# A change to a kernel

A Trainium2 kernel in raw Bass. Each change is traced through the code before it is run; then its result is given, and at the end why.

## The inputs

From the reference program:

~~~python
kernel_name = 'mk_adaln_d1_jaxref_r8_897bd7'
~~~

The reference program's inputs, by name, type and shape:

~~~text
L0_attn_x: float32 [8, 1024, 128]
L0_attn_Wq: float32 [512, 128]
L0_attn_Wk: float32 [512, 128]
L0_attn_Wv: float32 [1024, 128]
L0_attn_Wg: float32 [1024, 128]
L0_attn_Wo: float32 [128, 1024]
L0_attn_gn_weight: float32 [1024]
L0_attn_gn_bias: float32 [1024]
L0_ffn_W_r: float32 [128, 128]
L0_ffn_W_k: float32 [128, 128]
L0_ffn_W_v: float32 [128, 128]
L0_ffn_mu_r: float32 [128]
L0_ffn_mu_k: float32 [128]
L0_c: float32 [8, 128]
L0_wmod: float32 [128, 768]
~~~

## The kernel

This version passes the check below. Parts that the changes do not touch are left out, as marked.

~~~python
from contextlib import ExitStack
import numpy as np
import concourse.bass as bass
from concourse import mybir
F32 = mybir.dt.float32
F32R = mybir.dt.float32r
ALU = mybir.AluOpType
ACT = mybir.ActivationFunctionType
AXIS = mybir.AxisListType
P = 128
B, T, C = 8, 1024, 128
H, D, V = 8, 64, 128
PAIRS = H // 2
HALF = P // 2
QUARTER = D // 4
GC = 4
NCHUNK = B * T // P
NGROUP = NCHUNK // GC
CB = T // P
GB = CB // GC
W = GC * P
EPS = 1e-5
MID = T // 2
EARLY = 5
NX, NHT, NQ, NN, NY, NS = 7, 4, 2, 2 * GC, 4, 3
RING = 5
HOLD = {'mod_cols': 3, 'mod_gates': 3, 'nT0': 0, 'nT1': -1, 'q': 3, 'k': 1, 'v': 0, 'kT': 1, 'S': 2, 'gate': 0, 'n': 2, 'r': 2, 'ffn_k': 2, 'ffn': 1}
LAST, PARTS = NGROUP - 1, 2
# ... lines 29 to 35 stand in the diff
    "ffn_out", "ffn_psum", "gate", "gate_psum", "gate_clips", "gate_rows", "gates0", "gates1", "gates_psum", "gates_stored",
    "gn_mu", "gn_rstd", "gn_scale", "gn_var", "h2T", "h2T_edge", "hT_hi", "hT_lo", "h_full", "kT", "k_act",
    "k_odd0", "k_odd1", "k_psum", "last_apply", "last_delta", "last_ffn_out", "last_ffn_psum", "last_h2T",
    "last_heads", "last_k_act", "last_k_psum", "last_mix_k", "last_mix_r", "last_mv", "last_n1T", "last_neg",
    "last_out", "last_product", "last_r_psum", "last_r_tanh", "last_relu", "last_residual", "last_rstd",
    "last_scaled", "last_shift", "last_stats", "last_var", "last_y", "ln_apply0", "ln_apply1", "ln_mv0",
# ... lines 42 to 48 stand in the diff
    "w_mod", "w_qk", "w_qk_hi", "w_qk_lo", "w_v", "w_v_centred", "w_v_hi", "w_partners_hi", "w_partners_lo", "w_v_lo", "wffn_v",
    "wo_gated", "x0", "x1", "x2", "x3", "x4", "x5", "x6", "y", "zero_column",
)
PARTNERS = [(n + QUARTER) % (2 * QUARTER) for n in range(2 * QUARTER)]
def constants():
    inv_freq = (np.float32(1.0) / np.float32(10000.0) ** (np.arange(0, D, 2, dtype=np.float32) / np.float32(D)))
    angle = (np.arange(T, dtype=np.float32)[:, None] * inv_freq.astype(np.float32)[None, :]).astype(np.float32)
    cos, sin = np.cos(angle), np.sin(angle)
    tables = np.stack([np.concatenate([cos, cos], 1), np.concatenate([-sin, sin], 1)])
    tables = tables.reshape(2, T, 2, 2, QUARTER).transpose(0, 1, 3, 2, 4).reshape(2, T, D)
    cosines, sines = (table.reshape(T, 2, 2, QUARTER)[:, :, 1, :] for table in tables)
    rotary_q = np.concatenate([tables, tables], 2).transpose(2, 0, 1)
    rotary_q[:, 1, :] = rotary_q[:, 1, :].reshape(-1, len(PARTNERS), T)[:, PARTNERS, :].reshape(P, T)
# ... lines 62 to 72 left out
def build(nc, x, xT, cT, w_mod, w_qkT, w_gT, w_vT, w_oT, norm_wb, w_ffnT, ffn_mu, const, const_q, out):
    with ExitStack() as ctx:
        def sb(name, shape, dt=F32):
            return ctx.enter_context(nc.sbuf_tensor(name, shape, dt))
# ... lines 77 to 87 left out
        ident = const_part(P)
# ... lines 89 to 104 left out
        gate_rows = sb("gate_rows", [B, 2 * C])
        gate_pos = sb("gate_pos", [B, 2 * C])
        mod_cols = sb("mod_cols", [P, 4, B])
        minus_half = sb("minus_half", [P, 1])
        eps = sb("eps", [P, 1])
        warm = sb("warm", [P, 1])
        v_mean = sb("v_mean", [P, H])
        ln_stats = sb("ln_stats", [P, 2, GC, 6])
        ln_mv = sb("ln_mv", [P, 2, GC, 2])
        ln_var = sb("ln_var", [P, 2, GC])
        ln_neg = sb("ln_neg", [P, 2, GC])
        ln_rows = sb("ln_rows", [P, 2, 2, GC])
# ... lines 117 to 122 stand in the diff
        rot_k = sb("rot_k", [P, 2, H, D])
        sin_k = sb("sin_k", [P, H, D])
        k_odd = sb("k_odd", [P, 2, PAIRS, D])
        kT = sb("kT", [P, PAIRS, P])
        turned = sb("turned", [P, W])
        swapped = sb("swapped", [P, W])
        qT = sb("qT", [P, NQ, PAIRS, W])
        S = sb("S", [P, NS, PAIRS, V])
        v = sb("v", [P, 2, 2, PAIRS, V])
        A = sb("A", [P, 2, PAIRS, HALF])
        gn_sum = sb("gn_sum", [P, 2, 2, PAIRS])
        gn_var = sb("gn_var", [P, 2, 2, PAIRS])
# ... lines 135 to 144 left out
        r_tanh = by(GC, mix_r[:, :])
# ... lines 146 to 154 left out
        written_rows = nc.dram_tensor("written_rows", (2, 2, W), F32, kind="Internal").ap()
# ... lines 156 to 158 left out
        sem = {}
# ... lines 160 to 164 left out
            def wait_ge(self, name, value):
                if value > self.at.get(name, 0):
                    self.at[name] = value
                    self.e.wait_ge(sem[name], value)
        bank_of = {}
# ... lines 170 to 173 left out
        def heads_of(i):
            return (by(PAIRS, out_bank[:, :]), by(PAIRS, bank_of["heads", i])) if i in SPARE else [o[:, :, :] for o in O]
        def banks_before(i):
            return max((j + 1 for j in range(i) if (j in SPARE) == (i in SPARE)), default=0)
        def due(t, every, many, first=0):
            return (t // every,) if t % every == 0 and first <= t // every < many else ()
# ... lines 180 to 183 left out
        def from_halves(pair, which, n):
            return pair[:, :, which * W // 2:(which + 1) * W // 2].rearrange("p h (n t) -> p h n t", n=n)
# ... lines 186 to 188 left out
            return (2 * CB - 1) * (i // CB) + 2 * (i % CB) + half
        def swapped_keys(i):
            return "k_odd%d" % (i % 2), 32 * (i // 2 + 1)
        def stored(g):
            return "out%d" % (g % NX), 16 * (g // NX + (PARTS if g == LAST else 1))
        def gated(n):
            return ("y", n + 1) if n < LAST * H else ("last_y", n - LAST * H + 1)
        def chunks_of(part):
            return slice(part * PJ, (part + 1) * PJ)
        def tokens_of(part, shift=0):
            return slice(part * PW + shift, (part + 1) * PW + shift)
        def outs(g):
# ... lines 201 to 207 stand in the diff
            return ("tables%d" % c, 16) if c < EARLY_TABLES else ("late_tables", 16 * (CB - EARLY_TABLES))
        def loaded(g):
            return "x%d" % (g % NX), 16 * (g // NX + 1)
        def with_partners(w):
            return w.rearrange("c (a n q) -> c a n q", n=2, q=QUARTER)
        steps = range(-62, NCHUNK + 5)
        block = ctx.enter_context(nc.Block())
        @block.tensor
        def _(e):
            at = Passed(e)
            def take_bank(what, *free, adjoining=1):
                ready = [n for n in range(RING + 1 - adjoining) if not held & set(range(n, n + adjoining))]
                first = min(ready, key=lambda n: sorted(taken[n:n + adjoining], reverse=True))
                for n in range(first, first + adjoining):
                    for name, value in released.get(n, ()):
                        at.wait_ge(name, value)
                    released[n] = free
                    taken[n] = max(takes) + HOLD.get(what[0], 0)
                    takes.append(max(takes) + 1)
                bank_of[what] = ring[:, first:first + adjoining, :] if adjoining > 1 else ring[:, first, :]
                return bank_of[what]
            def hold_heads(i):
# ... lines 230 to 234 left out
                bank_of["heads", i] = ring[:, n, :]
# ... lines 236 to 240 left out
            def take_two(what, *free):
                pair = take_bank(what, *free, adjoining=2)
# ... lines 243 to 251 left out
            def transpose_halves(pair, at_column, tokens):
                for half, bank in enumerate(pair):
                    rows = halves(half)
                    done = e.transpose(bank[:, at_column:at_column + HALF], tokens[rows, :], ident[rows, rows])
                return done
            def mod_columns():
                bank = take_bank("mod_cols", ("mod_cols", 1))
# ... lines 259 to 263 left out
            def mod_gates():
                bank = bank_of["mod_gates"] = out_bank
# ... lines 266 to 269 left out
            def project_q_pair(p):
                cols = slice(p * P, (p + 1) * P)
                bank = take_bank(("q", p), ("cos_q", p + 1))
# ... lines 273 to 278 left out
                bank = bank_of["q_partners", p] = O[p % 2][:, :, :].rearrange("p n v -> p (n v)")
                split_matmul(bank, [mix_k[s][:, cols] for s in ("hi", "lo")], h_parts(0)).then_inc(sem["proj_q"])
            def warm_up(n):
                zeros = h2T[:, 0, 1:1 + P]
                at.wait_ge("zero_column", 1)
                for _ in range(n):
                    matmul(out_bank[:, 0:P], zeros, zeros, True, True)
            def keep_busy(bank, n, wide):
                data = wqk["hi"][:, 0:W] if wide else ident
                for _ in range(n):
                    matmul(bank[:, 0:W if wide else P], data[:, 0:P], data, True, True)
            def transpose_n(g, which):
                free = ("h_full", g + 1), ("h2T", g + 1)
                bank = take_bank((f"nT{which}", g), free[which])
                at.wait_ge("const", 16)
                for j in range(GC):
# ... lines 295 to 300 stand in the diff
                bank = take_bank(("q", m), ("cos_q", m + 1))
                at.wait_ge("w_qk_lo", 1)
                at.wait_ge("hT_hi", g + 1)
                at.wait_ge("hT_lo", g + 1)
                split_matmul(bank[:, :], [wqk[s][:, cols] for s in ("hi", "lo")], h_parts(g)).then_inc(sem["proj_q"])
            def project_k(i):
                g, j = divmod(i, GC)
                bank = take_bank(("k", i), ("sin_k", i + 1))
                at.wait_ge("w_qk_lo", 1)
                at.wait_ge("hT_hi", g + 1)
                at.wait_ge("hT_lo", g + 1)
                split_matmul(bank[:, :], h_parts(g, slice(j * P, (j + 1) * P)), [wqk[s][:, H * D:2 * H * D] for s in ("hi", "lo")]
                             ).then_inc(sem["proj_k"])
            def project_v(i, odd):
                g, j = divmod(i, GC)
                cols = slice(odd * W, (odd + 1) * W)
                bank = take_bank(("v", odd, i), ("v_" + "EO"[odd], i + 1))
# ... lines 318 to 322 left out
            def transpose_k(i):
                pair = take_two(("kT", i), ("A_E", i + 1), ("A_O", i + 1))
                at.wait_ge("rot_k", i + 1)
                flat = rot_k[:, i % 2, :, :].rearrange("p h d -> p (h d)")
# ... lines 327 to 329 left out
            def state(i):
                new = [take_bank(("S", half, i), ("S", states(i, half) + 1)) for half in range(1 if last(i) else 2)]
                at.wait_ge("rot_k", i + 1)
# ... lines 333 to 335 left out
                for n in range(PAIRS):
                    for half, bank in enumerate(new):
                        for odd in range(2):
                            rows = halves(half ^ odd)
                            keys = k_odd[rows, i % 2, n, :] if odd else rot_k[rows, i % 2, 2 * n, :]
                            done = matmul(bank[halves(odd), n * V:(n + 1) * V], keys, v[rows, i % 2, odd, n, :], True, True)
                done.then_inc(sem["state"])
            def queries(i, odd, n, half):
                g, j = divmod(i, GC)
                return qT[halves(odd), g % NQ, n, j * P + half * HALF:j * P + (half + 1) * HALF]
            def scores(i):
                at.wait_ge("qT", PAIRS * (i // GC + 1))
                at.wait_ge("kT", i + 1)
                for n in range(PAIRS):
                    for half in range(2):
                        for odd in range(2):
                            bank = bank_of["kT", i][halves(half ^ odd), odd, W // 2 + n * HALF:W // 2 + (n + 1) * HALF]
                            done = matmul(bank, kT[halves(odd), n, halves(half)], queries(i, odd, n, half), True, True)
                done.then_inc(sem["scores"])
            def attend(i):
# ... lines 356 to 365 left out
                for n in range(PAIRS):
                    for half in range(2):
                        for odd in range(2):
                            rows = halves(half ^ odd)
                            done = matmul(heads[odd][halves(half), n, :], A[rows, odd, n, :], v[rows, i % 2, odd, n, :],
# ... lines 371 to 383 left out
            def project_gate(n):
                g, h = divmod(n, H)
                cols = slice(h * V, (h + 1) * V)
                bank = take_bank(("gate", n), ("gate", n + 1))
                at.wait_ge("w_g_lo", 1)
                split_matmul(bank[:, :], [wg[s][:, cols] for s in ("hi", "lo")], h_parts(g)).then_inc(sem["gate_psum"])
            def turn_heads(m):
                g, n = divmod(m, PAIRS)
                pair = take_two(("n", m), ("last_scaled", 2 * PARTS) if m == NCHUNK - 1 else ("scaled", 2 * m + 2))
# ... lines 393 to 397 left out
            def project_out(n):
                g, h = divmod(n, H)
                if h == 0:
                    at.wait_ge("n_E", max(SPARE) + 1)
                    at.wait_ge("residual", g)
# ... lines 403 to 417 left out
            def last_transpose(part):
                bank = take_bank(("last_nT", part), ("last_h2T", part + 1))
                for j in range(PJ):
                    at.wait_ge("last_apply", PJ * part + j + 1)
                    done = e.transpose(bank[:, j * P:(j + 1) * P], normed[:, PJ * part + j, :], ident)
                done.then_inc(sem["last_n1T"])
            def last_r(part):
                bank = take_bank(("last_r", part), ("last_r_tanh", part + 1))
# ... lines 426 to 430 left out
            def last_k(part):
                bank = take_bank(("last_k", part), ("last_relu", part + 1))
                at.wait_ge("last_mix_k", part + 1)
                matmul(bank[:, 0:PW], wffn[:, 1, :], last_mixed["k"][:, tokens_of(part)], True, True).then_inc(sem["last_k_psum"])
            def last_ffn(part):
                bank = take_bank(("last_ffn", part), ("last_product", part + 1))
# ... lines 437 to 442 left out
            def project_r(g):
                bank = take_bank(("r", g), ("r_tanh", g + 1))
# ... lines 445 to 448 left out
                done.then_inc(sem["r_psum"])
            def project_ffn_k(g):
                bank = take_bank(("ffn_k", g), ("relu", g + 1))
# ... lines 452 to 455 left out
            def project_ffn_out(g):
                bank = take_bank(("ffn", g), ("product", g + 1))
# ... lines 458 to 478 left out
            scores(0)
# ... lines 480 to 486 left out
            scores(1)
# ... lines 488 to 496 left out
            scores(2)
# ... lines 498 to 506 left out
            scores(3)
# ... lines 508 to 517 left out
            scores(4)
            state(4)
            project_q(8)
            project_v(5, 1)
            project_gate(0)
            project_v(5, 0)
            project_gate(1)
            project_k(6)
            free_heads(3)
            for step in steps:
                for i in due(step - 6, 1, NCHUNK - 2):
                    project_out(2 * i + 1)
                for _ in due(step - 65, 1, 1):
                    project_r(LAST - 2)
                for i in due(step - 5, 1, NCHUNK - 1):
                    turn_heads(i)
                for i in due(step, 1, NCHUNK, 5):
                    transpose_k(i)
                for i in due(step - 1, 1, NCHUNK, 4):
                    attend(i)
                for i in due(step, 1, NCHUNK, 5):
                    scores(i)
                for i in due(step - 1, 1, NCHUNK, 4):
                    recall(i)
                for i in due(step, 1, NCHUNK, 5):
                    state(i)
                for g in due(step - 13, GC, LAST - 2):
                    project_r(g)
                for g in due(step - 13, GC, LAST - 1):
                    project_ffn_out(g)
                for m in due(step + 4, 1, NCHUNK, 9):
                    project_q(m)
                for i in due(step + 1, 1, NCHUNK, 6):
                    project_v(i, 1)
                for i in due(step - 4, 1, NCHUNK, 1):
                    project_gate(2 * i)
                for i in due(step + 1, 1, NCHUNK, 6):
                    project_v(i, 0)
                for g in due(step - 10, GC, LAST):
                    transpose_n(g, 1)
                for i in due(step - 4, 1, NCHUNK, 1):
                    project_gate(2 * i + 1)
                for i in due(step + 2, 1, NCHUNK, 7):
# ... lines 561 to 566 stand in the diff
            project_out(2 * (NCHUNK - 2) + 1)
            project_ffn_k(LAST - 1)
            last_out(0)
            last_out(1)
            project_r(LAST - 1)
            project_ffn_out(LAST - 1)
            at.wait_ge("n_O", NCHUNK)
            keep_busy(O[1][:, :, :].rearrange("p n v -> p (n v)"), 5, True)
            last_transpose(0)
            keep_busy(O[1][:, :, :].rearrange("p n v -> p (n v)"), 4, True)
            last_transpose(1)
            last_k(0)
# ... lines 579 to 584 left out
        def _(e):
            at = Passed(e)
            def split_w(name, raw_w, parts):
                e.activation(parts["hi"][:, :], raw_w, ACT.Copy).then_inc(sem[name + "_hi"])
            def scale_v_mean():
                at.wait_ge("v_sum", 1)
                e.activation(v_mean[:, :], v_mean[:, :], ACT.Copy, scale=1.0 / V).then_inc(sem["v_mean"])
            def round_w_v(odd):
                cols = slice(odd * W, (odd + 1) * W)
                at.wait_ge("w_v_centred", 1 if odd else 2)
                e.activation(wv["hi"][:, cols], raw_vc[:, cols], ACT.Copy).then_inc(sem["w_v_hi"])
            def split_w_g():
                at.wait_ge("w_g", 16)
                split_w("w_g", raw_g, wg)
            def scale_norm():
                at.wait_ge("gn_mu", 32)
                e.activation(gn[:, 0, :], gn[:, 0, :], ACT.Copy, scale=float(np.sqrt(V))).then_inc(sem["gn_scale"])
            def norm_apply(g, which):
                at.wait_ge(f"ln_shift{which}", g + 1)
                at.wait_ge("n0T", min(g + NORM_AHEAD, BY_ROWS) if which else g)
                at.wait_ge("n1T", g if which else g - NORM_AHEAD + 1)
# ... lines 606 to 620 stand in the diff
                e.activation(hT["hi"][:, g % NHT, :], h_full[:, :], ACT.Copy).then_inc(sem["hT_hi"])
            def copy_v(i, odd):
                eo = "EO"[odd]
                at.wait_ge("proj_v_" + eo, i + 1)
                at.wait_ge("o", i - 1)
                at.wait_ge("state", i - 1)
                if odd:
                    for half in range(2):
                        done = e.activation(v[halves(half), i % 2, 1, :, :], by(PAIRS, bank_of["v", odd, i][halves(1 - half), :]), ACT.Copy)
                    done.then_inc(sem["v_O"])
                else:
                    e.activation(v[:, i % 2, 0, :, :], by(PAIRS, bank_of["v", odd, i][:, :]), ACT.Copy).then_inc(sem["v_E"])
            def copy_kT(i):
                at.wait_ge("T_k", i + 1)
                at.wait_ge("scores", i)
                e.activation(in_halves(kT[:, :, :]), from_halves(bank_of["kT", i], 0, PAIRS), ACT.Copy).then_inc(sem["kT"])
# ... lines 637 to 651 left out
            def gate_silu(n):
                at.wait_ge("gate_psum", n + 1)
                at.wait_ge(*gated(n - 2))
                e.activation(gate[:, n % 2, :], bank_of["gate", n][:, :], ACT.Silu).then_inc(sem["gate"])
            def scale_head(n):
# ... lines 657 to 660 left out
                e.activation(in_halves(by(GC, y[:, n % NY, :])), from_halves(bank_of["n", n // 2], n % 2, GC), ACT.Identity, bias=gn[:, 1, h:h + 1],
                             scale=gn[:, 0, h:h + 1]).then_inc(sem["scaled"])
            def modulate2(g):
# ... lines 664 to 668 left out
                e.activation(h2T[:, half, 1:1 + W], bank_of["nT1", g], ACT.Identity, bias=mod_cols[:, 2, b:b + 1],
                             scale=mod_cols[:, 3, b:b + 1]).then_inc(sem["h2T"])
                if half:
                    at.wait_ge("h2T", g)
                    e.activation(h2T[:, half, 0:1], h2T[:, half - 1, W:W + 1], ACT.Copy).then_inc(sem["h2T_edge"])
            def act_r(g):
                at.wait_ge("r_psum", g + 1)
                e.activation(r_tanh, by(GC, bank_of["r", g][:, :]), ACT.Tanh, scale=0.5).then_inc(sem["r_tanh"])
            def round_w_k():
                at.wait_ge("w_ffn", 32)
                e.activation(wk["hi"][:, :], wffn[:, 1, :], ACT.Copy).then_inc(sem["w_k_hi"])
            def round_w_partners():
                at.wait_ge("w_qk", 16)
                e.activation(with_partners(mix_k["hi"][:, :]), with_partners(raw_qk[:, 0:H * D])[:, :, ::-1, :], ACT.Copy
                             ).then_inc(sem["w_partners_hi"])
            def round_mix(g):
                at.wait_ge("proj_q", PAIRS)
                at.wait_ge("mix_k", g + 1)
                at.wait_ge("k_psum", g)
                e.activation(mix_k["hi"][:, :], delta[:, :], ACT.Copy).then_inc(sem["mix_k_hi"])
            def act_k(g):
                at.wait_ge("k_psum", g + 1)
                e.activation(k_act[:, :], bank_of["ffn_k", g][:, :], ACT.Relu).then_inc(sem["relu"])
                at.wait_ge("relu", g + 1)
# ... lines 693 to 696 left out
            def last_apply(part):
                at.wait_ge("last_shift", part + 1)
                at.wait_ge("n0T", BY_ROWS)
                at.wait_ge("n1T", LAST)
                for j in range(GC)[chunks_of(part)]:
                    e.activation(normed[:, j, :], X[:, LAST % NX, j, :], ACT.Identity, bias=ln_shift[:, 1, j:j + 1],
                                 scale=ln_rstd[:, 1, j:j + 1]).then_inc(sem["last_apply"])
            def last_scale(part):
                these = chunks_of(part)
                for n in LAST_HEADS:
# ... lines 707 to 709 left out
                    turned_head = from_halves(bank_of["n", NCHUNK - 1], n % 2, GC)
                    e.activation(in_halves(by(GC, y[:, n % NY, :])[:, these, :]), turned_head[:, :, these, :], ACT.Identity,
                                 bias=gn[:, 1, h:h + 1], scale=gn[:, 0, h:h + 1]).then_inc(sem["last_scaled"])
            def last_edge():
                at.wait_ge("mix_k", LAST - 1)
                at.wait_ge("h2T", LAST)
                e.activation(h2T[:, 1, 0:1], h2T[:, 0, W:W + 1], ACT.Copy).then_inc(sem["h2T_edge"])
            def last_modulate(part):
                at.wait_ge("last_n1T", part + 1)
                e.activation(h2T[:, 1, tokens_of(part, 1)], bank_of["last_nT", part][:, 0:PW], ACT.Identity,
                             bias=mod_cols[:, 2, B - 1:B], scale=mod_cols[:, 3, B - 1:B]).then_inc(sem["last_h2T"])
            def last_relu(part):
                at.wait_ge("last_k_psum", part + 1)
                e.activation(last_mixed["k"][:, tokens_of(part)], bank_of["last_k", part][:, 0:PW], ACT.Relu).then_inc(sem["last_relu"])
            def last_act_r(part):
                at.wait_ge("last_r_psum", part + 1)
                e.activation(last_tanh[:, chunks_of(part), :], by(PJ, bank_of["last_r", part][:, 0:PW]), ACT.Tanh, scale=0.5
# ... lines 727 to 738 left out
            norm_apply(0, 0)
# ... lines 740 to 749 left out
            norm_apply(1, 0)
# ... lines 751 to 765 left out
            norm_apply(2, 0)
# ... lines 767 to 770 left out
            round_h(2)
            copy_kT(4)
            square(3, 0)
            square(3, 1)
            copy_v(5, 1)
            gate_silu(0)
            copy_v(5, 0)
            gate_silu(1)
            copy_kT(5)
            scale_head(0)
            scale_head(1)
            for step in steps:
                for i in due(step, 1, NCHUNK, 4):
                    square(i, 0)
                for i in due(step, 1, NCHUNK, 4):
                    square(i, 1)
                for g in due(step - 12, GC, LAST - 1):
                    act_r(g)
                for i in due(step + 2, 1, NCHUNK, 6):
                    copy_v(i, 1)
                for i in due(step - 3, 1, NCHUNK, 1):
                    gate_silu(2 * i)
                for i in due(step + 2, 1, NCHUNK, 6):
                    copy_v(i, 0)
                for g in due(step - 9, GC, LAST):
                    modulate2(g)
                for i in due(step - 3, 1, NCHUNK, 1):
                    gate_silu(2 * i + 1)
                for g in due(step + 6, GC, NGROUP, 3):
# ... lines 800 to 811 stand in the diff
                    scale_head(2 * i)
                for i in due(step - 3, 1, NCHUNK - 1, 1):
                    scale_head(2 * i + 1)
                for g in due(step - 9, GC, LAST):
                    round_mix(g)
            last_scale(0)
            last_scale(1)
            act_k(LAST - 1)
            act_r(LAST - 1)
            last_edge()
            last_apply(0)
            last_modulate(0)
# ... lines 824 to 829 left out
        def _(e):
# ... lines 831 to 839 left out
            def mod_columns():
                bank = bank_of["mod_cols"]
                at.wait_ge("mod_cols_psum", 1)
                for n in range(4):
                    done = e.tensor_scalar(mod_cols[:, n, :], bank[:, n * B:(n + 1) * B], float(n % 2), None, ALU.add)
                done.then_inc(sem["mod_cols"])
            def mod_gates():
                raw = bank_of["mod_gates"][0:B, 0:2 * C]
                rows = gate_rows[:, :]
                at.wait_ge("gates_psum", 1)
                e.tensor_scalar(gate_pos[:, :], raw, 0.25, None, ALU.max).then_inc(sem["gate_clips"])
                e.tensor_scalar(rows, raw, -0.25, None, ALU.min).then_inc(sem["gate_clips"])
# ... lines 852 to 855 left out
                e.scalar_tensor_tensor(out=rows, in0=raw, scalar=0.0, in1=rows, op0=ALU.is_lt,
                                       op1=ALU.mult).then_inc(sem["gate_clips"])
                at.wait_ge("gate_clips", 3)
                e.tensor_tensor(rows, gate_pos[:, :], rows, ALU.add).then_inc(sem["gate_rows"])
            def ffn_weights(b):
                at.wait_ge(*gates_of(b))
                at.wait_ge("w_ffn", 32)
                at.wait_ge("ffn_psum", GB * (b - 1))
                e.scalar_tensor_tensor(out=wffn_v[:, b % 2, :], in0=wffn[:, 2, :], scalar=0.5, in1=gates[:, b % 2, C:2 * C],
                                       op0=ALU.mult, op1=ALU.mult).then_inc(sem["wffn_v"])
            def norm_stats(g, which):
                if which == 0:
# ... lines 868 to 874 stand in the diff
                for j in range(GC):
                    at.wait_ge(f"ln_stats{which}", GC * g + j + 1)
                    done = e.bn_aggr(ln_mv[:, which, j, :], ln_stats[:, which, j, :])
                done.then_inc(sem[f"ln_mv{which}"])
            def full_h(g):
                b = g // GB
                at.wait_ge("n0T", g + 1)
                if g == 0:
                    at.wait_ge("mod_cols", 1)
                at.wait_ge("hT_lo", g)
                e.tensor_scalar(h_full[:, :], bank_of["nT0", g], mod_cols[:, 1, b:b + 1], mod_cols[:, 0, b:b + 1],
                                ALU.mult, ALU.add).then_inc(sem["h_full"])
            def apply_rows(g):
                b = g // GB
                at.wait_ge("rows_read", 32 * (g - BY_ROWS + 1))
                at.wait_ge("hT_lo", g)
                e.scalar_tensor_tensor(out=h_full[:, :], in0=x_turned[:, :], scalar=mod_cols[:, 1, b:b + 1], in1=row_of[:, 0, :],
                                       op0=ALU.mult, op1=ALU.mult).then_inc(sem["rows_applied"])
# ... lines 893 to 896 left out
            def rotate_q_pair(p):
                at.wait_ge("const_q0", 16)
                at.wait_ge("proj_q", p + 1)
                at.wait_ge("qT", p - 1)
                e.tensor_tensor((turned, swapped)[p % 2][:, :], bank_of["q_partners", p], rotary_q[:, 1, 0:W], ALU.mult
                                ).then_inc(sem["sin_q"])
                e.tensor_tensor(qT[:, 0, p, :], bank_of["q", p][:, :], rotary_q[:, 0, 0:W], ALU.mult).then_inc(sem["cos_q"])
            def rotate_q(m):
                g, p = divmod(m, PAIRS)
                tokens = slice((g % GB) * W, (g % GB + 1) * W)
                bank = bank_of["q", m]
                at.wait_ge("const_q%d" % (g % GB), 16)
                at.wait_ge("proj_q", m + 1)
                at.wait_ge("qT", PAIRS)
# ... lines 911 to 913 left out
                e.tensor_tensor(qT[:, g % NQ, p, :], bank[:, :], rotary_q[:, 0, tokens], ALU.mult).then_inc(sem["cos_q"])
                at.wait_ge("sin_q", m + 1)
                at.wait_ge("qT", m)
                e.stream_shuffle(swapped[:, :], turned[:, :], PARTNERS).then_inc(sem["swapped"])
            def rotate_k(i):
                c, bank = i % CB, bank_of["k", i]
# ... lines 920 to 929 left out
                e.tensor_tensor(in_quarters(rot_k[:, i % 2, :, :]), k, cos.broadcast_to([P, 2 * H, 2, QUARTER]), ALU.mult
                                ).then_inc(sem["cos_k"])
                at.wait_ge("rot_k", i)
                e.tensor_tensor(in_quarters(sin_k[:, :, :]), k[:, :, ::-1, :], sin.broadcast_to([P, 2 * H, 2, QUARTER]),
                                ALU.mult).then_inc(sem["sin_k"])
            def mask(i, odd):
                eo = "EO"[odd]
                at.wait_ge("scores", i + 1)
                at.wait_ge("attend", i)
                e.tensor_tensor(A[:, odd, :, :], by(PAIRS, bank_of["kT", i][:, odd, W // 2:W]),
                                causal.unsqueeze(1).broadcast_to([P, PAIRS, HALF]), ALU.mult).then_inc(sem["A_" + eo])
            def add_state(i):
                for half in range(1 if last(i) else 2):
                    k = states(i, half)
                    new, old = S[:, k % NS, :, :], S[:, (k - 1) % NS, :, :]
                    added = by(PAIRS, bank_of["S", half, i][:, :])
# ... lines 946 to 963 left out
            def residual(g):
                xg = X[:, g % NX, :, :]
                at.wait_ge("out_head", H * (g + 1))
                e.tensor_tensor(xg, xg, by(GC, out_bank[:, :]), ALU.add).then_inc(sem["residual"])
# ... lines 968 to 986 left out
            def ffn_product(g):
                at.wait_ge("ffn_psum", g + 1)
                at.wait_ge("r_tanh", g + 1)
                e.scalar_tensor_tensor(out=product, in0=r_tanh, scalar=1.0, in1=by(GC, bank_of["ffn", g][:, :]),
                                       op0=ALU.add, op1=ALU.mult).then_inc(sem["product"])
            def last_gate(n):
                at.wait_ge("gate", n + 1)
                at.wait_ge("scaled", n + 1)
# ... lines 995 to 1020 left out
            def last_mix(part):
# ... lines 1022 to 1024 left out
                at.wait_ge("hT_hi", NGROUP)
                at.wait_ge("hT_lo", NGROUP)
                at.wait_ge("swapped", NCHUNK - PAIRS)
                at.wait_ge("qT", NCHUNK)
# ... lines 1029 to 1037 left out
            def last_product(part):
# ... lines 1039 to 1042 left out
                e.scalar_tensor_tensor(out=last_products[:, these, :], in0=last_tanh[:, these, :], scalar=1.0,
                                       in1=by(PJ, bank_of["last_ffn", part][:, 0:PW]), op0=ALU.add,
# ... lines 1045 to 1050 left out
            full_h(0)
# ... lines 1052 to 1065 left out
            full_h(1)
# ... lines 1067 to 1087 left out
            full_h(2)
# ... lines 1089 to 1100 left out
            for step in steps:
# ... lines 1102 to 1105 left out
                for g in due(step + 10, GC, NGROUP, 4):
# ... lines 1107 to 1120 left out
                    sum_squares(i, 0)
                for i in due(step - 1, 1, NCHUNK, 5):
                    sum_squares(i, 1)
                for i in due(step, 1, NCHUNK, 5):
                    add_state(i)
                for i in due(step - 5, 1, NCHUNK - 2, NCHUNK - GC):
                    last_gate(2 * i)
                for i in due(step - 5, 1, NCHUNK - 1, NCHUNK - GC):
                    last_gate(2 * i + 1)
                for g in due(step - 13, GC, LAST - 1):
                    ffn_product(g)
                for m in due(step + 4, 1, NCHUNK, 9):
# ... lines 1133 to 1138 stand in the diff
                    norm_heads(i, 1)
                for i in due(step + 2, 1, NCHUNK, 7):
                    rotate_k(i)
                for g in due(step - 8, GC, LAST):
                    residual(g)
            last_heads(0)
            last_heads(1)
            last_residual(0)
            last_stats(0)
            last_residual(1)
            last_stats(1)
            ffn_product(LAST - 1)
# ... lines 1151 to 1157 left out
        def _(e):
            at = Passed(e)
            def norm_rstd(g, which):
                at.wait_ge(f"ln_mv{which}", g + 1)
                at.wait_ge(*normed_by(g, which))
                e.tensor_tensor(ln_var[:, which, :], ln_mv[:, which, :, 1], eps[:, :].broadcast_to([P, GC]), ALU.add
                                ).then_inc(sem[f"ln_var{which}"])
                e.tensor_scalar(ln_neg[:, which, :], ln_mv[:, which, :, 0], -1.0, None, ALU.mult)
                at.wait_ge(f"ln_var{which}", g + 1)
                e.tensor_tensor(ln_rstd[:, which, :], ln_var[:, which, :], minus_half[:, :].broadcast_to([P, GC]), ALU.pow
                                ).then_inc(sem[f"ln_rstd{which}"])
                at.wait_ge(f"ln_rstd{which}", g + 1)
                e.tensor_tensor(ln_shift[:, which, :], ln_neg[:, which, :], ln_rstd[:, which, :], ALU.mult
                                ).then_inc(sem[f"ln_shift{which}"])
# ... lines 1172 to 1179 left out
                at.wait_ge("hT_lo", 1)
                cols, heads = slice(odd * W, (odd + 1) * W), slice(odd * PAIRS, (odd + 1) * PAIRS)
                at.wait_ge("v_mean", 1)
                e.tensor_tensor(by(PAIRS, raw_vc[:, cols]), by(PAIRS, raw_v[:, cols]),
                                v_mean[:, heads].unsqueeze(2).broadcast_to([P, PAIRS, V]), ALU.subtract).then_inc(sem["w_v_centred"])
            def split_w_g():
                at.wait_ge("w_g_hi", 1)
                e.tensor_tensor(wg["lo"][:, :], raw_g, wg["hi"][:, :].bitcast(F32), ALU.subtract).then_inc(sem["w_g_lo"])
            def low_h(g):
                at.wait_ge("h_full", g + 1)
                at.wait_ge("hT_hi", g + 1)
                e.tensor_tensor(hT["lo"][:, g % NHT, :], h_full[:, :], hT["hi"][:, g % NHT, :].bitcast(F32), ALU.subtract
# ... lines 1192 to 1198 stand in the diff
                at.wait_ge(*gates_of(b))
                at.wait_ge("w_ffn", 32)
                at.wait_ge("out_head", H * (GB * b - 1) + (half + 1) * PAIRS)
                e.tensor_tensor(wo_gated[:, these, :], wo[:, these, :],
                                gates[:, b % 2, 0:C].unsqueeze(1).broadcast_to([P, PAIRS, C]), ALU.mult).then_inc(sem["wo_gated"])
            def rotate_q(m):
                g, p = divmod(m, PAIRS)
                q = qT[:, g % NQ, p, :]
                if g == 0:
                    at.wait_ge("cos_q", m + 1)
                    at.wait_ge("sin_q", m + 1)
                    e.tensor_tensor(q, q, (turned, swapped)[m % 2][:, :], ALU.subtract).then_inc(sem["qT"])
                else:
                    at.wait_ge("swapped", m - PAIRS + 1)
                    e.tensor_tensor(q, q, swapped[:, :], ALU.add).then_inc(sem["qT"])
            def rotate_k(i):
                turned, sin = (a.rearrange("p h (k n d) -> p n (h k) d", k=2, n=2) for a in (rot_k[:, i % 2, :, :], sin_k[:, :, :]))
# ... lines 1216 to 1218 left out
                done.then_inc(sem["rot_k"])
# ... lines 1220 to 1229 left out
            def gate_head(n):
                at.wait_ge("gate", n + 1)
                at.wait_ge("scaled", n + 1)
# ... lines 1233 to 1299 left out
            for step in steps:
                for g in due(step + 7, GC, NGROUP, 3):
                    low_h(g)
                for g in due(step + 8, GC, NGROUP, BY_ROWS):
# ... lines 1304 to 1320 left out
                for g in due(step + 13, GC, NGROUP, 4):
# ... lines 1322 to 1332 left out
        def _(e):
            at = Passed(e)
            def load_x(g):
                if g >= NX:
                    at.wait_ge(*stored(g - NX))
                e.dma_start(X[:, g % NX, :, :], x_rows[g]).then_inc(sem["x%d" % (g % NX)], 16)
            def store(g):
                at.wait_ge("ffn_out", g + 1)
                e.dma_start(out_rows[g], X[:, g % NX, :, :]).then_inc(sem["out%d" % (g % NX)], 16)
            def swap_k(i):
                at.wait_ge("rot_k", i + 1)
                at.wait_ge("state", i - 1)
                for half in range(2):
                    odd_heads = rot_k[halves(1 - half), i % 2, :, :].rearrange("p (n e) d -> p n e d", e=2)[:, :, 1, :]
                    e.dma_start(k_odd[halves(half), i % 2, :, :], odd_heads).then_inc(sem["k_odd%d" % (i % 2)], 16)
# ... lines 1348 to 1353 stand in the diff
                e.dma_start(row_of[:, :, :], written_rows[g % 2].unsqueeze(0).broadcast_to([P, 2, W])).then_inc(sem["rows_read"], 16)
            def load_tables(c):
                columns = const[:, n_const + c * H * D:n_const + (c + 1) * H * D]
                e.dma_start(key_tables[:, c, :, :, :].rearrange("p k h d -> p (k h d)"), columns).then_inc(sem[tables(c)[0]], 16)
            def load_rotary(g):
                tokens = slice(g * W, (g + 1) * W)
                e.dma_start(rotary_q[:, :, tokens], const_q.rearrange("p (k t) -> p k t", k=2)[:, :, tokens]).then_inc(sem["const_q%d" % g], 16)
            def store_gates():
                at.wait_ge("gate_rows", 1)
                e.dma_start(stored_rows, gate_rows[:, :]).then_inc(sem["gates_stored"], 16)
            def load_gates(b):
                at.wait_ge("gates_stored", 16)
# ... lines 1366 to 1385 left out
            load_x(2)
            load_tables(3)
            swap_k(1)
            for n in range(3, NX):
                load_x(n)
                load_tables(n + 1)
            store_gates()
            swap_k(2)
            swap_k(3)
            load_gates(0)
            for step in steps:
                for g in due(step + 64, GC, NGROUP, 7):
# ... lines 1398 to 1409 stand in the diff
                    load_gates(b)
            for part in range(PARTS):
                last_store(part)
            for g in range(NGROUP - NX, NGROUP):
                at.wait_ge(*stored(g))
def kernel(L0_attn_x, L0_attn_Wq, L0_attn_Wk, L0_attn_Wv, L0_attn_Wg, L0_attn_Wo, L0_attn_gn_weight,
           L0_attn_gn_bias, L0_ffn_W_r, L0_ffn_W_k, L0_ffn_W_v, L0_ffn_mu_r, L0_ffn_mu_k, L0_c, L0_wmod):
    import concourse.bacc as bacc
    from concourse.bass_utils import run_bass_kernel_spmd
    def a(v):
        return np.asarray(v)
    def quarters(w):
# ... lines 1422 to 1446 left out
~~~

## The check

Each version is built for the chip and then run in the instruction-level simulator with its race detector on. The run must end, and the outputs must be finite and agree with the reference within bounds. A version can fail by a data race, a semaphore race, a deadlock, NaN or inf, wrong values, a read of memory that it has not written, or a refusal by the build. The simulator fills memory that was never written with NaN and refuses most reads of bytes that still belong to an earlier tile.

## Change 1, to the kernel above

~~~diff
--- before.py
+++ after.py
@@ -29,7 +29,7 @@
 PJ, PW = GC // PARTS, W // PARTS
 LAST_HEADS = 2 * NCHUNK - 2, 2 * NCHUNK - 1
 NORM_AHEAD = 4
-BY_ROWS = 3
+BY_ROWS = 4
 EARLY_TABLES = 4
 SEMAPHORES = (
     "A_E", "A_O", "S", "T_k", "attend", "cond", "const", "const_q0", "const_q1", "cos_k", "cos_q", "delta",
@@ -42,7 +42,7 @@
     "ln_mv1", "ln_rstd0", "ln_rstd1", "ln_shift0", "ln_shift1", "ln_stats0", "ln_stats1", "ln_var0", "ln_var1",
     "mix_k", "mix_k_hi", "mix_k_lo", "mix_r", "mod_cols", "mod_cols_psum", "n0T", "n1T", "nT_psum", "n_E",
     "n_O", "o", "out0", "out1", "out2", "out3", "out4", "out5", "out6", "out_head", "product", "proj_k",
-    "proj_q", "proj_v_E", "proj_v_O", "qT", "r_psum", "r_tanh", "relu", "residual", "rot_k", "rows_applied", "rows_read", "rows_scaled", "rows_written", "scaled", "scores",
+    "proj_q", "proj_v_E", "proj_v_O", "qT", "r_psum", "r_tanh", "relu", "residual", "rot_k", "rows_applied", "rows_act", "rows_read", "rows_written", "scaled", "scores",
     "silu_c", "sin_k", "sin_q", "small_consts", "sq_E", "sq_O", "state", "sum_E", "sum_O",
     "swapped", "tables0", "tables1", "tables2", "tables3", "late_tables", "v_E",
     "v_O", "v_mean", "v_sum", "w_ffn", "w_g", "w_g_hi", "w_g_lo", "w_k_hi", "w_k_lo",
@@ -117,6 +117,7 @@
         ln_rstd, ln_shift = ln_rows[:, :, 0, :], ln_rows[:, :, 1, :]
         row_of = sb("row_of", [P, 2, W])
         x_turned = sb("x_turned", [P, W])
+        rows = sb("rows", [2 * GC, P])
         normed = sb("normed", [P, GC, C])
         h_full = sb("h_full", [P, W])
         hT = {s: sb("hT_" + s, [P, NHT, W], F32R) for s in ("hi", "lo")}
@@ -201,7 +202,11 @@
             banks = [by(GC, out_bank[:, :]), O[0][:, :, :] if g == LAST else by(GC, out_bank[:, :])]
             return [banks[j // PJ][:, j, :] for j in range(GC)]
         def normed_by(g, which):
-            return ("rows_written", 16 * (g - BY_ROWS)) if which == 0 and g > BY_ROWS else ("ln_apply%d" % which, GC * g)
+            return ("n0T", g) if which == 0 and g > BY_ROWS else ("ln_apply%d" % which, GC * g)
+        def copied_rows(g):
+            return 2 * (g - BY_ROWS) + 1
+        def scaled_rows(g):
+            return 2 * (g - BY_ROWS) + 2
         def gates_of(b):
             return "gates%d" % (b % 2), 16 * (b // 2 + 1)
         def tables(c):
@@ -295,6 +300,10 @@
                     at.wait_ge(f"ln_apply{which}", GC * g + j + 1)
                     done = e.transpose(bank[:, j * P:(j + 1) * P], normed[:, j, :], ident)
                 done.then_inc(sem[f"n{which}T"])
+            def turn_rows(g):
+                bank = take_bank(("rows", g), ("rows_act", copied_rows(g)))
+                at.wait_ge("ln_shift0", g + 1)
+                e.transpose(bank[0:2 * GC, 0:P], ln_rows[:, 0, :, :].rearrange("p k j -> p (k j)"), ident).then_inc(sem["n0T"])
             def project_q(m):
                 g, p = divmod(m, PAIRS)
                 cols = slice(p * P, (p + 1) * P)
@@ -561,6 +570,10 @@
                     project_k(i)
                 for g in due(step - 12, GC, LAST - 1):
                     project_ffn_k(g)
+                for g in due(step + 5, GC, BY_ROWS, 3):
+                    transpose_n(g, 0)
+                for g in due(step + 9, GC, NGROUP, BY_ROWS):
+                    turn_rows(g)
                 for i in due(step - 5, 1, NCHUNK - 1):
                     project_out(2 * i)
             turn_heads(NCHUNK - 1)
@@ -606,15 +619,15 @@
                 for j in range(GC):
                     e.activation(normed[:, j, :], X[:, g % NX, j, :], ACT.Identity, bias=ln_shift[:, which, j:j + 1],
                                  scale=ln_rstd[:, which, j:j + 1]).then_inc(sem[f"ln_apply{which}"])
-            def write_rows(g):
-                at.wait_ge("ln_shift0", g + 1)
-                e.dma_start(written_rows[g % 2].rearrange("k (j p) -> p (k j)", p=P), ln_rows[:, 0, :, :].rearrange("p k j -> p (k j)"),
-                            allow_slow_non_contiguous=True).then_inc(sem["rows_written"], 16)
+            def copy_rows(g):
+                at.wait_ge("n0T", g + 1)
+                at.wait_ge("rows_written", 16 * (g - BY_ROWS))
+                e.activation(rows[:, :], bank_of["rows", g][0:2 * GC, 0:P], ACT.Copy).then_inc(sem["rows_act"])
             def scale_rows(g):
                 b = g // GB
                 at.wait_ge("rows_read", 32 * (g - BY_ROWS + 1))
                 e.activation(row_of[:, 1, :], row_of[:, 1, :], ACT.Identity, bias=mod_cols[:, 0, b:b + 1],
-                             scale=mod_cols[:, 1, b:b + 1]).then_inc(sem["rows_scaled"])
+                             scale=mod_cols[:, 1, b:b + 1]).then_inc(sem["rows_act"])
             def round_h(g):
                 at.wait_ge("h_full", g + 1)
                 at.wait_ge("gate_psum", H * (g - NHT + 1))
@@ -800,12 +813,14 @@
                     round_h(g)
                 for g in due(step - 11, GC, LAST - 1):
                     act_k(g)
-                for g in due(step + 11, GC, NGROUP, BY_ROWS):
-                    write_rows(g)
+                for g in due(step + 7, GC, BY_ROWS, 3):
+                    norm_apply(g, 0)
                 for g in due(step + 8, GC, NGROUP, BY_ROWS):
                     scale_rows(g)
                 for g in due(step - 8, GC, LAST):
                     norm_apply(g, 1)
+                for g in due(step + 10, GC, NGROUP, BY_ROWS):
+                    copy_rows(g)
                 for i in due(step + 2, 1, NCHUNK, 6):
                     copy_kT(i)
                 for i in due(step - 3, 1, NCHUNK - 1, 1):
@@ -868,7 +883,6 @@
                     at.wait_ge(*loaded(g))
                 else:
                     at.wait_ge("residual", g + 1)
-                at.wait_ge(*normed_by(g, which))
                 at.wait_ge(f"ln_shift{which}", g)
                 for j in range(GC):
                     e.bn_stats(ln_stats[:, which, j, :], X[:, g % NX, j, :]).then_inc(sem[f"ln_stats{which}"])
@@ -1133,6 +1147,8 @@
                     rotate_q(m)
                 for i in due(step - 1, 1, NCHUNK, 4):
                     norm_heads(i, 0)
+                for g in due(step + 5, GC, BY_ROWS, 3):
+                    full_h(g)
                 for g in due(step + 6, GC, NGROUP, BY_ROWS):
                     apply_rows(g)
                 for i in due(step - 1, 1, NCHUNK, 4):
@@ -1192,7 +1208,7 @@
                                 ).then_inc(sem["hT_lo"])
             def add_rows(g):
                 at.wait_ge("rows_applied", g - BY_ROWS + 1)
-                at.wait_ge("rows_scaled", g - BY_ROWS + 1)
+                at.wait_ge("rows_act", scaled_rows(g))
                 e.tensor_tensor(h_full[:, :], h_full[:, :], row_of[:, 1, :], ALU.add).then_inc(sem["h_full"])
             def gate_weights(b, half):
                 these = slice(half * PAIRS, (half + 1) * PAIRS)
@@ -1348,6 +1364,9 @@
             def load_turned(g):
                 at.wait_ge("rows_applied", g - BY_ROWS)
                 e.dma_start(x_turned[:, :], xT[:, g * W:(g + 1) * W]).then_inc(sem["rows_read"], 16)
+            def write_rows(g):
+                at.wait_ge("rows_act", copied_rows(g))
+                e.dma_start(written_rows[g % 2].rearrange("k (j p) -> (k j) p", p=P), rows[:, :]).then_inc(sem["rows_written"], 16)
             def spread_rows(g):
                 at.wait_ge("rows_written", 16 * (g - BY_ROWS + 1))
                 at.wait_ge("h_full", g)
@@ -1398,12 +1417,14 @@
                     load_x(g)
                 for g in due(step + 37, GC, LAST):
                     store(g)
-                for g in due(step + 60, GC, NGROUP, BY_ROWS):
+                for g in due(step + 61, GC, NGROUP, BY_ROWS):
                     spread_rows(g)
-                for g in due(step + 60, GC, NGROUP, BY_ROWS):
+                for g in due(step + 61, GC, NGROUP, BY_ROWS):
                     load_turned(g)
                 for i in due(step + 55, 1, NCHUNK, 4):
                     swap_k(i)
+                for g in due(step + 62, GC, NGROUP, BY_ROWS):
+                    write_rows(g)
                 for b in due(step + 52, 1, 2, 1):
                     load_gates(b)
                 for b in due(step + 58, CB, B, 2):
~~~

### Trace

1. The hunks in order.
   - `BY_ROWS` goes from 3 to 4. With B·T/P = 64, NCHUNK = 64, NGROUP = 16 and GB = 2.
   - Semaphore `rows_scaled` leaves and `rows_act` enters.
   - A new SBUF buffer `rows` [8, 128].
   - `normed_by` returns `("n0T", g)` for g > 4. Helpers `copied_rows` and `scaled_rows` appear.
   - PE gains `turn_rows` (a ring bank, `n0T`), plus `transpose_n(3, 0)` in the loop.
   - ACT loses its DMA `write_rows`; `copy_rows` appears, `scale_rows` increments `rows_act`, and `norm_apply(3, 0)` joins the loop.
   - Vector `norm_stats` loses its `normed_by` wait, and `full_h(3)` joins the loop.
   - GpSimd `add_rows` waits on `rows_act`.
   - SP gains `write_rows`; spread and load move from +60 to +61.

2. Which trips run.
   - `due(step + 5, GC, BY_ROWS, 3)` gives only g = 3, at step 7 on PE and vector. `norm_apply(3, 0)` falls at ACT step 5.
   - For g = 4: `turn_rows` PE step 7, `copy_rows` ACT step 6, `scale_rows` ACT step 8, `apply_rows` vector step 10, `add_rows` GpSimd step 8. On SP, write is at -46 and spread at -45.
   - For g = 15: turn at 51, copy at 50, scale at 52, SP write at -2. Every group 0 to 15 gets one h path: `full_h` for 0 to 3, rows for 4 to 15. `low_h` and `round_h` still start at 3 in their loops.

3. Layout and legality of `turn_rows`.
   - `ln_rows[:, 0, :, :]` is [128, 2, 4], flattened to [128, 8] with index k·4+j. The transpose puts row k·4+j, column p into `bank[0:8, 0:128]`, fp32, 512 bytes of one bank.
   - `copy_rows` moves [8, 128] from PSUM to SBUF on ScalarE, which may read PSUM. SP then stores to `"k (j p) -> (k j) p"`, so token j·128+p of row k receives the right value. DMA touches SBUF and DRAM only.
   - Growth is 512 bytes per partition; the total cannot be formed from the printed lines.
   - The name `rows` is also assigned inside `mod_gates` and a few PE helpers, but locally. `copy_rows` and `write_rows` assign none, so they see the new tensor.

4. Can the counts of `rows_act` be met by the wrong increment?
   - Only ACT increments it: copy(4) at step 6 gives 1, scale(4) at 8 gives 2, copy(5) at 10 gives 3, scale(5) at 12 gives 4. Copy and scale never share a step.
   - `copied_rows(4)` = 1, `scaled_rows(4)` = 2, `scaled_rows(15)` = 24. The counts agree, and the Trainium skill states ScalarE's queue is strict FIFO.
   - `n0T` is PE only: 4 after `transpose_n(3, 0)`, 5 after `turn_rows(4)`, so `n0T >= g + 1` in `copy_rows` means turn g.

5. Reuse of `ln_rows`.
   - `norm_rstd(4, 0)` waits `("ln_apply0", 16)`, the four applies of group 3, now in the loop. `norm_rstd(5, 0)` waits `n0T` 5, the transpose of group 4. Each reader finishes first.
   - The wait dropped from `norm_stats` guarded `ln_rows`, which that function does not write. Its own target `ln_mv` was read by `norm_rstd(g-1)`, and `ln_shift0 >= g` stays in place.

6. Reuse of `rows`, `written_rows`, `row_of` and `x_turned`.
   - `copy_rows(g)` waits `rows_written >= 16*(g - BY_ROWS)`: the prior store has landed.
   - Does `write_rows(g)` overwrite `written_rows[g % 2]` while spread(g-2) reads it? It waits for copy(g), which on ACT follows scale(g-1) (step 4g-12 before 4g-10), and that waited `rows_read >= 32*(g - 4)`. Spread(g-1) and all earlier ones had landed.
   - Spread(g) waits `rows_written` 16(g-3) and `h_full` g; for g = 4, 16 and 4. `load_turned(4)` waits 0, then `rows_applied` 1 for g = 5. Only one write is in flight at a time, since copy(g+1) needs the store of g; `rows_read` is waited at whole multiples of 32.

7. `normed` and the h path of group 3.
   - `norm_apply(3, 0)` waits `ln_shift0` 4, `n0T` 3, `n1T` 0. The next writer, `norm_apply(0, 1)` at ACT step 8, waits `n0T` min(4, 4) = 4. `last_apply` uses `n0T` 4 too.
   - `full_h(3)` waits `n0T` 4 and `hT_lo` 3, and uses b = 1.

8. Does `round_h(3)` at ACT step 6 close a cycle?
   - It needs `full_h(3)` at vector step 7, which needs `transpose_n(3, 0)` at PE step 7, which needs ACT step 5. ACT step 6 does its squares, its `copy_v` copies and `gate_silu(6)`, `gate_silu(7)` before `round_h`, so PE step 7 gets the releases it may need.
   - Which bank does `transpose_n(3, 0)` take? Running the ring from turn_heads with holds n 2, kT 1, S 2, q 3, v 0, gate 0, k 1: the takes through `project_k(9)` leave values S or v banks reused at 7 and 8, q at 7, gate(6) at 6, k at 10. The minimum is gate(6), freed by `gate_silu(6)`. `turn_rows(4)` then takes v(8) or q(11), freed by ACT `copy_v` or by vector `rotate_q(11)`, both ahead of the blocked point. The k(9) bank, whose `sin_k` comes after `full_h(3)`, is not chosen, although hidden heads holds could shift this.

9. Vector before `full_h(3)` runs `rotate_q(11)`, which waits `qT` 11, GpSimd's `rotate_q(10)`; GpSimd stops at `low_h(3)`, step 5, until `hT_hi` 4. Is `rotate_q(10)` earlier? In the passing code vector `apply_rows(4)` at step 10 follows `rotate_q(14)`, which needs `rotate_q(13)`, while `add_rows(4)` at GpSimd step 8 waits for it. So `rotate_q(m)` sits at step m-6 or earlier, provided its loop is uniform, and m = 10 is at step 4 or earlier. No cycle there.

10. `norm_rstd(4, 0)` seems to sit in the +13 loop, GpSimd step 3, and now waits for ACT step 5. ACT's `gate_silu(5)` before it needs `y` 4, that is `gate_head(3)`. The same inference (`low_h(4)` at step 9 behind `gate_silu(15)`) puts `gate_head(2i+1)` at step i+2 or earlier, so step 3 at the latest. Whether it precedes `norm_rstd` inside step 3 lies in left-out lines; nothing printed shows it after.

11. SP order: swap_k(9) in step -46 needs `rot_k` 10, reached after vector `rotate_k(9)` at step 7, with nothing from SP later. Write(4), spread(4), then swap_k(10), needed by `state(10)` at PE step 10. The wait for copy(4) ends at PE step 7. At -38, write(6) precedes `store(0)` at -37, and spread(6), after `store(0)`, feeds ACT step 16; `ffn_out` 1 is due around vector step 13. This drains.

12. Weighing: no race, unwritten read or count mismatch follows from the printed lines. The remaining risk is a hang around group 3, through the hidden order in GpSimd step 3. The riskiest new access is the DRAM rewrite in `write_rows`, closed by `scale_rows(g-1)` waiting `rows_read` before `copy_rows(g)` increments `rows_act`. The forecast is a pass.

Verdict before the run: it passes the check (chance of passing: 80 in 100).

### Result

The version passed the check. It also gave the right result on a Trainium2 chip.

## Why change 1 passed

A near version deadlocked:

~~~text
DeadlockException: Deadlock detected!
simulate(): machine quiescent with 6 timeline(s) still parked — deadlock:
  Core 0: ACT waits for PE, PE waits for ACT.
  Core 0: ACT is stuck at I-9203 (EventSemaphore, just before kernel.py:647): T_k (Sem103) is 5 and must be >= 6. PE I-653 (Matmult, kernel.py:260) would add 1, but comes 8 instructions after I-645, where PE is stuck; 58 more instructions would add to it.
  Core 0: PE is stuck at I-645 (EventSemaphore, just before kernel.py:260): rows_act (Sem205) is 0 and must be >= 1. ACT I-9210 (Activation, kernel.py:623) would add 1, but comes 5 instructions after I-9203, where ACT is stuck; 25 more instructions would add to it.
[cut]
~~~

From that version to this one (the hunks that bear on the fault; 4 others are left out):

~~~diff
--- before.py
+++ after.py
@@ -30,5 +30,5 @@
 LAST_HEADS = 2 * NCHUNK - 2, 2 * NCHUNK - 1
 NORM_AHEAD = 4
-BY_ROWS = 3
+BY_ROWS = 4
 EARLY_TABLES = 4
 SEMAPHORES = (
@@ -541,6 +541,4 @@
                 for i in due(step - 5, 1, NCHUNK - 1):
                     turn_heads(i)
-                for g in due(step + 9, GC, NGROUP, BY_ROWS):
-                    turn_rows(g)
                 for i in due(step, 1, NCHUNK, 5):
                     transpose_k(i)
@@ -573,4 +571,8 @@
                 for g in due(step - 12, GC, LAST - 1):
                     project_ffn_k(g)
+                for g in due(step + 5, GC, BY_ROWS, 3):
+                    transpose_n(g, 0)
+                for g in due(step + 9, GC, NGROUP, BY_ROWS):
+                    turn_rows(g)
                 for i in due(step - 5, 1, NCHUNK - 1):
                     project_out(2 * i)
@@ -796,6 +798,4 @@
                 for i in due(step, 1, NCHUNK, 4):
                     square(i, 1)
-                for g in due(step + 10, GC, NGROUP, BY_ROWS):
-                    copy_rows(g)
                 for g in due(step - 12, GC, LAST - 1):
                     act_r(g)
@@ -814,8 +814,12 @@
                 for g in due(step - 11, GC, LAST - 1):
                     act_k(g)
+                for g in due(step + 7, GC, BY_ROWS, 3):
+                    norm_apply(g, 0)
                 for g in due(step + 8, GC, NGROUP, BY_ROWS):
                     scale_rows(g)
                 for g in due(step - 8, GC, LAST):
                     norm_apply(g, 1)
+                for g in due(step + 10, GC, NGROUP, BY_ROWS):
+                    copy_rows(g)
                 for i in due(step + 2, 1, NCHUNK, 6):
                     copy_kT(i)
~~~

The easiest place to break is the ring bank that `turn_rows` takes. Its next taker on PE must wait for `("rows_act", copied_rows(g))`, so `copy_rows(g)` must stand on ACT ahead of any ACT wait for that taker.

In the near version `BY_ROWS = 3` put `turn_rows(3)` at PE step 3 and `copy_rows(3)` at ACT step 2. ACT's `copy_kT(5)`, however, already stands before the loop. The message fits: ACT is parked on T_k 5 of 6, PE on rows_act 0 of 1. PE's I-653 follows I-645 by 8, the transposes of one `transpose_k`. So `transpose_k(5)` most likely took the bank of `turn_rows(3)`; the message does not name the bank.

Here `BY_ROWS = 4` puts the first `turn_rows` at PE step 7, now after that step's `transpose_k(7)`. The first later one is `transpose_k(8)`. On ACT, step 6 runs `copy_rows(4)` before `copy_kT(8)`, so the release comes first, and the same offsets hold for every g up to 15. The old PE position with `BY_ROWS = 4` would leave `copy_kT(7)`, ACT step 5, ahead of `copy_rows(4)`; not run.

The deciding rule, a bank's release must precede the wait for its next taker, comes from the code and the message.

The trace in hindsight. The forecast was right. Step 2's positions (PE 7, ACT 6) are the numbers that decide the case, and step 4's counts recompute. Step 8 came nearest, but asked only which banks `transpose_n(3, 0)` and `turn_rows(4)` take. Who takes the rows bank next, and whether `copy_rows(4)` precedes `copy_kT(8)`, went untested; step 12 named the DRAM rewrite as the riskiest access instead. Step 8's choice of bank is a guess, because the held-bank lines are left out. Steps 9 and 10 infer the positions of GpSimd lines that are left out. The pass settles the doubts of steps 8, 9 and 10 about a hang on the simulator's run.

To carry over. When a new user joins a ring of PSUM banks, find each possible next taker of its bank and check that the releasing instruction precedes, on its own engine, every wait for that taker, including copies hoisted before the loop.
